# A change to a kernel

A Trainium2 kernel in raw Bass. Each change is traced through the code before it is run; then its result is given, and at the end why.

## The inputs

The reference program's inputs, by name, type and shape:

~~~text
L0_attn_a_x: float32 [1, 2048, 128]
L0_attn_a_w_qkv: float32 [384, 128]
L0_attn_a_w_out: float32 [128, 128]
L0_attn_b_ln_scale: float32 [128]
L0_attn_b_ln_bias: float32 [128]
L0_attn_b_Wq: float32 [128, 1024]
L0_attn_b_Wkv: float32 [128, 512]
L0_attn_b_qn_scale: float32 [64]
L0_attn_b_qn_bias: float32 [64]
L0_attn_b_kn_scale: float32 [64]
L0_attn_b_kn_bias: float32 [64]
L0_attn_b_Wout: float32 [1024, 128]
L0_ffn_Wqkv: float32 [6, 128, 3072]
L0_ffn_q_scale: float32 [6, 64]
L0_ffn_k_scale: float32 [6, 64]
L0_ffn_Wo: float32 [6, 1024, 128]
L0_ffn_ln_g: float32 [6, 128]
L0_ffn_ln_b: float32 [6, 128]
L0_ffn_W1: float32 [6, 128, 682]
L0_ffn_b1: float32 [6, 682]
L0_ffn_W2: float32 [6, 341, 128]
L0_ffn_b2: float32 [6, 128]
~~~

## The kernel

This version passes the check below. Parts that the changes do not touch are left out, as marked.

~~~python
from contextlib import ExitStack
import numpy as np
import concourse.bass as bass
from concourse import mybir
F32 = mybir.dt.float32
F32R = mybir.dt.float32r
BF16 = mybir.dt.bfloat16
ALU = mybir.AluOpType
ACT = mybir.ActivationFunctionType
AX = mybir.AxisListType
S = 2048
D = 128
NCH = S // 128
NB = S // 512
DEPTH = 6
H, DH = 16, 64
WIN = 32
INNER = H * DH
# ... lines 19 to 21 left out
START = 1
NEG = -1.0e30
def shape_constants():
# ... lines 25 to 38 left out
    half = np.arange(0, DH, 2, dtype=f)
# ... lines 40 to 58 left out
    cols = [hi_q * 1.0 - lo_q, lo_q * 1.0, hi_k * 1.0 - lo_k, lo_k * 1.0,
# ... lines 60 to 63 left out
    at, place = 0, {}
    for name, a in parts.items():
        place[name] = (at, a.shape[1])
        at += a.shape[1]
    return np.concatenate(list(parts.values()), 1), place
def build(nc, A, out, place, stages=("A", "S0", "B", "S1")):
    n_const = A["shape_constants"].shape[1]
    ctx = ExitStack()
    with ctx:
# ... lines 73 to 81 left out
        ident_b = sb("ident_b", [128, 128], BF16)
        mask_qk = sb("mask_qk", [128, 128], BF16)
# ... lines 84 to 91 left out
        normed = sb("normed", [128, S])
# ... lines 93 to 95 left out
        slot = [ctx.enter_context(nc.psum_tensor(f"slot{i}", [128, 1024], F32)) for i in range(4)]
# ... lines 97 to 102 left out
        wq_rows = sb("wq_rows", [128, 16, 32], F32, mem)
        wk_rows = sb("wk_rows", [128, 16, 32], F32, mem)
        wv_cols = sb("wv_cols", [128, D], F32, mem)
# ... lines 106 to 109 left out
        QH = [[sb(f"QH0{hh}", [128, S], F32R, mem) for hh in range(4)],
              [sb(f"QH1{hh}", [128, S], F32R, mem) for hh in range(4)]]
        Q4 = sb("Q4", [128, 2, 512], F32R, mem)
        KT = [sb(f"KT{i}", [128, S], F32R, mem) for i in range(2)]
        V4 = [sb(f"V4{i}", [128, NCH, 4, 32], F32, mem) for i in range(2)]
        part_max = sb("part_max", [128, NCH, 4, 4], F32, mem)
# ... lines 116 to 185 left out
        names = ("consts_in x_in wa_in setup_pool setup_dve setup_act xm_done "
# ... lines 187 to 198 left out
                 "wk_raw_in w2_in gate_b_in value_b_in ln_cols_in b2_in value_mm a_ispread a_apart").split()
# ... lines 200 to 261 left out
        def dve_affine(dve, idx, dst, g, bias):
            def finish(b, c, r):
                cols = slice(b * 512, b * 512 + 512)
                dve.tensor_tensor(dst[:, cols], c, r, ALU.mult).then_inc(s["ln_half"], 1)
                dve.wait_ge(s["ln_half"], START + idx * NB + b + 1)
                dve.tensor_scalar(dst[:, cols], dst[:, cols], g, bias, ALU.mult, ALU.add)\
# ... lines 268 to 275 left out
        CHUNKS = NCH * DEPTH
# ... lines 277 to 284 left out
        def read_steps(eng, call, step, longest):
            for k in range(NCH):
                step(0, CHUNKS * call, BLOCKS * call, k, 0, EVER)
            with eng.Fori(1, DEPTH) as L:
                for k in range(NCH):
                    step(L, L * NCH + CHUNKS * call, L * NB + BLOCKS * call, k, -EVER, EVER)
# ... lines 291 to 307 left out
        def sp_stack(sp, call):
# ... lines 309 to 317 left out
            def load_scales(layer):
                for j, name in enumerate(("q_scale", "k_scale")):
# ... lines 320 to 332 left out
            def load_w2(layer):
                for j, (a, n) in enumerate(FT):
                    sp.dma_start(W2[0:n, j, :], A["W2"][bass.ds(layer, 1), a:a + n, :].rearrange("a p n -> p (a n)"))\
                      .then_inc(s["w2_in"], 16)
            def load_b1(layer, i):
                for j, (a, n) in enumerate(FT):
                    sp.dma_start(b1[0:n, i, j:j + 1], A["b1"][bass.ds(layer, 1), i * DFF + a:i * DFF + a + n]
                                 .rearrange("a p -> p a")).then_inc(s["gate_b_in" if i else "value_b_in"], 16)
            def load_cols(layer):
                for j, name in enumerate(("ln_g", "ln_b")):
# ... lines 343 to 347 left out
            def window_values(g, c):
                par = c % 2
                sp.wait_ge(s["v_sb"], START + g + c + 1)
                sp.sem_inc(s["passed"], 1)
                sp.wait_ge(s["pv_mm"], START + (max(g + c - 1, 0) if isinstance(g, int) else g + c - 1))
                for x in range(2):
                    cols = slice(512 * x, 512 * x + 512)
                    for w in range(1, 4):
                        sp.dma_start(VW[par][64 * x:64 * x + 64, w, :], V[par][32 * w - 32:32 * w + 32, cols])\
                          .then_inc(s["vs_in"], 16)
                    sp.dma_start(VW[par][64 * x:64 * x + 32, 0, :], V[1 - par][96:128, cols])\
                      .then_inc(s["vs_in"], 16)
                    sp.dma_start(VW[par][64 * x + 32:64 * x + 64, 0, :], V[par][0:32, cols])\
                      .then_inc(s["vs_in"], 16)
            def layer(L, following, after):
                first = isinstance(L, int) and L == 0
                g, f = L * NCH + CHUNKS * call, L * NB + BLOCKS * call
# ... lines 365 to 368 left out
                for c in range(NCH):
                    if c == NCH - 1 and following is not None:
# ... lines 371 to 421 left out
        def pe_stack(pe, call):
            n0 = norms_before(call)
            def project_in(o, ring, third):
                for i in range(2):
                    cols = slice(third * INNER + i * 512, third * INNER + (i + 1) * 512)
                    out = o[:, i * 512:(i + 1) * 512]
                    pe.matmul(out, x_hi[ring][:, :], w_hi[:, cols], start=True, stop=False)
                    pe.matmul(out, x_hi[ring][:, :], w_lo[:, cols], start=False, stop=False)
                    mm = pe.matmul(out, x_lo[ring][:, :], w_hi[:, cols], start=False, stop=True)
# ... lines 431 to 435 left out
            def first_layer(o, i, j, a, m):
                return pe.matmul(o, W1[:, i * DFF + a:i * DFF + a + m], normed[:, 0:512], start=True, stop=True)
            def step(layer, g, f, k, lo, hi):
# ... lines 439 to 479 left out
                if c is not None:
                    if c % NCH == 0:
                        pe.wait_ge(s["wo_in"], START + 16 * (layer + DEPTH * call + c // NCH + 1))
# ... lines 483 to 517 left out
                if b is not None:
# ... lines 519 to 524 left out
                    for t, (j, a, m) in enumerate(VALUE_TILES):
# ... lines 526 to 548 left out
                if c is not None:
                    pe.wait_ge(s["pt_sb"], START + g + c + 1)
                    pe.wait_ge(s["vs_in"], START + VS * (g + c + 1))
                    pe.sem_inc(s["passed"], 1)
                    for h in range(H):
                        r = slice(64 * (h % 2), 64 * (h % 2) + 64)
# ... lines 555 to 562 left out
                if c is not None:
# ... lines 564 to 576 left out
                    first = 0 if c % NCH == 0 else 1
                    for i in range(2):
                        pe.matmul(slot[3][:, i * 512:(i + 1) * 512], ident_b[:, :],
                                  mask_win[:, first:first + 1, :].to_broadcast([128, 8, 2 * WIN]),
                                  start=True, stop=False, skip_group_check=True)
                    for h in range(H):
                        r = 64 * (h % 2)
                        col = (h % 2) * 512 + (h // 2) * 64
                        for w in range(4):
                            mm = pe.matmul(slot[3][32 * w:32 * w + 32, col:col + 64],
                                           qT[r:r + 64, h // 2, 32 * w:32 * w + 32],
                                           kT[r:r + 64, h // 2, 32 * w:32 * w + 64],
                                           start=False, stop=True, skip_group_check=True)
# ... lines 590 to 623 left out
        def act_stack(act, call):
# ... lines 625 to 634 left out
            def step(layer, g, f, k, lo, hi):
# ... lines 636 to 734 left out
                if b is not None:
# ... lines 736 to 738 left out
                    act.activation(normed[:, 0:512], normed[:, 0:512], ACT.Identity, scale=ffn_cols[:, 0:1],
# ... lines 740 to 744 left out
        def pool_stack(pool, call):
            n0 = norms_before(call)
            def rest_of_third(layer, nth, raw_w, i):
                cols = slice(i * INNER, (i + 1) * INNER)
                pool.wait_ge(s["w_hi_done"], START + third_of(call, layer, nth))
                pool.tensor_tensor(w_lo[:, cols], raw_w[:, :], w_hi[:, cols].bitcast(F32), ALU.subtract)\
                    .then_inc(s["w_lo_done"], 1)
            def sin_half(i, c, done):
                src = raw[i].rearrange("p (h x d) -> p h x d", h=H, x=2)
                dst = rot_sin[i].rearrange("p (h x d) -> p h x d", h=H, x=2)
                for x in range(2):
                    col = (c % NCH) * DH + 32 * x
# ... lines 757 to 762 left out
            def step(layer, g, f, k, lo, hi):
# ... lines 764 to 797 left out
                if b is not None:
                    pool.wait_ge(s["ln_eps"], START + n0 + f + b + 1)
                    col = slice(4 * (b % NB), 4 * (b % NB) + 4)
# ... lines 801 to 806 left out
        def tables_before(layer, c):
            if isinstance(layer, int):
                layer, c = layer + c // NCH, c % NCH
                return 4 if layer == 0 else 4 + 16 * (layer - 1) + 4 * (c // 4 + 1)
            return layer * 16 + 4 * (c // 4) - 8
        def dve_stack(dve, call):
# ... lines 813 to 816 left out
            def cos_half(i, c, done):
                col = (c % NCH) * DH
# ... lines 819 to 827 left out
            def step(layer, g, f, k, lo, hi):
# ... lines 829 to 831 left out
                if c is not None:
                    dve.wait_ge(s["s_mm"], START + g + c + 1)
                    dve.tensor_reduce(row_max[:, :], slot[3][:, :].rearrange("p (h k) -> p h k", h=H),
                                      AX.X, ALU.max).then_inc(s["max_done"], 1)
# ... lines 836 to 854 left out
                if c is not None:
                    dve.wait_ge(s["q_evac"], START + g + c + 1)
                    dve.tensor_reduce(norm2[0][:, :], heads(sq[0][:, :]), AX.X, ALU.add).then_inc(s["cq_done"], 1)
# ... lines 858 to 861 left out
                if b is not None:
                    dve.wait_ge(s["ln_var"], START + n0 + f + b + 1)
                    col = slice(4 * (b % NB), 4 * (b % NB) + 4)
# ... lines 865 to 873 left out
                if c is not None:
                    dve.wait_ge(s["probs_exp"], START + g + c + 1)
                    dve.tensor_reduce(row_sum[:, :], heads(probs[:, :]), AX.X, ALU.add).then_inc(s["sum_done"], 1)
# ... lines 877 to 882 left out
                if c is not None:
                    dve.wait_ge(s["y_mm"], START + g + c + 1)
                    t0 = (c % NCH) * 128
                    for p, o in ((slice(0, 64), 0), (slice(64, 128), 1)):
# ... lines 887 to 889 left out
                if b is not None:
# ... lines 891 to 893 left out
                    dve.tensor_tensor(normed[:, 0:512], centred[:, 0:512], slot[3][:, 0:512], ALU.mult)\
# ... lines 895 to 899 left out
                if c is not None:
                    dve.wait_ge(s["k_evac"], START + g + c + 1)
                    dve.tensor_reduce(norm2[1][:, :], heads(sq[1][:, :]), AX.X, ALU.add).then_inc(s["ck_done"], 1)
# ... lines 903 to 906 left out
                if b is not None and hi > 0:
# ... lines 908 to 911 left out
                    for i, name in enumerate(names_of):
                        col = slice((b % NB) * 4 * DH, (b % NB + 1) * 4 * DH)
# ... lines 914 to 924 left out
                if b is not None:
# ... lines 926 to 929 left out
                    for p, o in ((slice(0, 64), 0), (slice(64, 128), 1)):
                        cols = slice(t0 + o, t0 + o + 512)
                        dve.scalar_tensor_tensor(out=XA[p, cols], in0=slot[3][p, 512:1024], scalar=ffn_cols[p, 2:3],
                                                 in1=XB[p, cols], op0=ALU.add, op1=ALU.add).then_inc(s["f_done"], 1)
# ... lines 934 to 967 left out
            for i, name in enumerate(names_of):
                dve.tensor_tensor(rot[i][:, :].rearrange("p (c d) -> p c d", d=DH),
                                  const(name).rearrange("p (c d) -> p c d", d=DH),
                                  qk_scales[:, i:i + 1, :].to_broadcast([128, NCH, DH]), ALU.mult)\
                   .then_inc(s["tables_done"], 1)
            read_steps(dve, call, step, 11)
            for b in range(NB):
                dve.wait_ge(s["f_done"], START + 2 * (BLOCKS * (call + 1) - NB + b + 1))
                for p, o in ((slice(0, 64), 0), (slice(64, 128), 1)):
                    dve.tensor_tensor(XM[p, b * 512:b * 512 + 512], XM[p, b * 512:b * 512 + 512],
                                      XA[p, b * 512 + o:b * 512 + o + 512], ALU.add).then_inc(s["xm_done"], 1)
        A_ROWS = 24
        XM0 = 8 * ("S0" in stages)
# ... lines 981 to 999 stand in the diff
            return NB * (g + 1) + A_TURN[n] if n in A_TURN and g + 1 < A_GROUPS else None
        def turns_done(g, n):
# ... lines 1002 to 1008 left out
        def pool_setup(pool):
            pool.memset(minus_half[:, :], -0.5).then_inc(s["setup_pool"], 1)
            pool.memset(ones[:, :], 1.0).then_inc(s["setup_pool"], 1)
            for i in range(2):
                pool.memset(V4[i][:, :, :, :], 0.0).then_inc(s["setup_pool"], 1)
                for hh in range(4):
                    pool.memset(QH[i][hh][:, :].bitcast(F32), 0.0).then_inc(s["setup_pool"], 1)
# ... lines 1016 to 1019 left out
        def pe_setup(pe):
            pe.wait_ge(s["consts_in"], START + 16)
            pe.wait_ge(s["x_in"], START + 16)
            for c in range(NCH):
# ... lines 1024 to 1041 left out
        def dve_setup(dve):
            dve.memset(wq_rows[:, :, :], 0.0)
            dve.memset(wk_rows[:, :, :], 0.0)
# ... lines 1045 to 1053 left out
            dve.tensor_copy(ident_b[:, :], ident)
            dve.tensor_copy(mask_qk[:, :], const("mask_qk"))
# ... lines 1056 to 1060 left out
            for rep in range(3):
                rows = slice(AH * rep, AH * rep + AH)
                dve.tensor_scalar(wq_rows[:, :, rows], wt[:, 0], AH ** -0.5, None, ALU.mult)
                dve.tensor_copy(wk_rows[:, :, rows], wt[:, 1])
            dve.tensor_copy(wv_cols[:, :], slot[2][:, 256:384]).then_inc(s["setup_dve"], 1)
        def sp_first(sp):
            for m in range(NB * A_GROUPS):
                par, b, side = m // NB % 2, m % NB, m % 2
                sp.wait_ge(s["a_hi"], START + m + 1)
                sp.sem_inc(s["passed"], 1)
                sp.wait_ge(s["a_lo"], START + m + 1)
                for j, src in enumerate((neg_hi, neg_lo)):
# ... lines 1073 to 1075 left out
                sp.sem_inc(s["passed"], 1)
                sp.wait_ge(s["a_dma"], START + 128 * m)
                for hh in range(4):
                    for j in range(2):
                        r = 32 * hh + A_ROWS + j
# ... lines 1081 to 1127 stand in the diff
              .then_inc(s["a_nt"], 1)
        def pe_first(pe):
            pe_norm(pe, LN_A, lambda b: XM[:, b * 512:b * 512 + 512],
# ... lines 1131 to 1148 stand in the diff
                for e in range(2):
                    mm = pe.matmul(o[:, 512 * e + c0:512 * e + 512], KT[par][:, 128 * k:128 * k + 128],
                                   QH[par][2 * half + e][:, 512 * qb + c0:512 * qb + 512], start=True, stop=True)
                if k >= 4 * qb:
                    for e in range(2):
                        mm = pe.matmul(o[:, 512 * e + c0:512 * e + c0 + 128], ident_b[:, :], mask_kq[:, :],
                                       start=False, stop=True, skip_group_check=True)
                mm.then_inc(s["a_s"], 1)
            def values(at):
                g, n = A_ALL[at]
                qb, k = A_UNITS[n]
                c0 = max(0, 128 * (k - 4 * qb))
                if n == 0:
                    pe.wait_ge(s["a_vsb"], START + g + 1)
# ... lines 1163 to 1165 left out
                for hh in range(4):
                    mm = pe.matmul(slot[3][32 * hh:32 * hh + 32, c0:512], V4[g % 2][:, k, hh, :],
                                   Pa[(2 * at + hh // 2) % 4][:, 512 * (hh % 2) + c0:512 * (hh % 2) + 512],
                                   start=(k == 0), stop=(k >= 4 * qb), skip_group_check=True)
# ... lines 1170 to 1192 left out
            for at, (g, n) in enumerate(A_ALL):
                qb, k = A_UNITS[n]
                last, turned = NB * g + qb - 1, turn_beside(g, n)
                for half in range(2):
# ... lines 1197 to 1202 stand in the diff
                            sums(last)
                        if k == 2 and last >= 0:
                            spread(last)
                        if k == 3 and last >= 0:
                            project(last)
                        if turned is not None:
                            pe.wait_ge(s["a_yadd"], START + max(last + 1, 0))
# ... lines 1210 to 1224 stand in the diff
                act.activation(rounded[:, b % 2, :], slot[2][:, :], ACT.Copy).then_inc(s["a_round"], 1)
                act.wait_ge(s["a_round"], START + m + 1)
                act.activation(scaled[:, b % 2, 0:512], rounded[:, b % 2, 0:512].bitcast(F32), ACT.Copy,
                               scale=const("rows")[:, 0:1])
                act.activation(scaled[:, b % 2, 512:1024], rounded[:, b % 2, 512:1024].bitcast(F32),
                               ACT.Identity, scale=const("rows")[:, 2:3], bias=const("rows")[:, 4:5])\
                   .then_inc(s["a_scaled"], 1)
            if kind == "v":
                act.wait_ge(s["a_v"], START + g + 1)
                act.activation(V4[g % 2][:, :, :, 0:AH].rearrange("p k h d -> p (k h) d"),
                               slot[2][:, 0:512].rearrange("p (x d) -> p x d", d=AH), ACT.Copy)\
                   .then_inc(s["a_vsb"], 1)
        def act_turn(act, m):
            act.wait_ge(s["a_nt"], START + m + 1)
            act.wait_ge(s["a_rows"], START + 32 * m)
            act.activation(neg_hi[:, :], slot[3][0:16, 512:640], ACT.Copy, scale=-1.0).then_inc(s["a_hi"], 1)
# ... lines 1241 to 1250 stand in the diff
                act.activation(Oa[:, :], slot[3][:, 0:512], ACT.Copy).then_inc(s["a_osb"], 1)
            for at, (g, n) in enumerate(A_ALL):
                qb, k = A_UNITS[n]
                c0 = max(0, 128 * (k - 4 * qb))
                for half in range(2):
                    act.wait_ge(s["a_s"], START + 2 * at + half + 1)
                    if at >= 2:
                        act.wait_ge(s["a_pv"], START + at - 1)
                    act.activation(Pa[(2 * at + half) % 4].rearrange("p (e q) -> p e q", e=2)[:, :, c0:512],
                                   slot[half][:, :].rearrange("p (e q) -> p e q", e=2)[:, :, c0:512],
                                   ACT.Exp).then_inc(s["a_exp"], 1)
                    if half:
                        if k == 0 and at:
                            take_output(NB * g + qb - 1)
# ... lines 1265 to 1277 stand in the diff
                dve.scalar_tensor_tensor(out=Q4[:, b % 2, :], in0=slot[2][:, 0:512], scalar=const("rows")[:, 1:2],
                                         in1=scaled[:, b % 2, 0:512], op0=ALU.mult, op1=ALU.add)
                dve.scalar_tensor_tensor(out=KT[par][:, cols], in0=slot[2][:, 512:1024],
# ... lines 1281 to 1292 stand in the diff
            for hh in range(4):
                r = slice(32 * hh, 32 * hh + 32)
                ins = pool.tensor_copy(QH[g % 2][hh][r, 512 * b:512 * b + 512], Q4[r, b % 2, :].bitcast(F32))
            ins.then_inc(s["a_apart"], 1)
        def pool_first(pool):
            pool_norm(pool, LN_A)
            for m in range(NB * A_GROUPS):
# ... lines 1300 to 1307 stand in the diff
            dve.wait_ge(s["a_hi"], START + m + 1)
            dve.scalar_tensor_tensor(out=neg_lo[:, :], in0=slot[3][0:16, 512:640], scalar=-1.0,
                                     in1=neg_hi[:, :].bitcast(F32), op0=ALU.mult, op1=ALU.subtract)\
               .then_inc(s["a_lo"], 1)
        def dve_first(dve):
            dve.wait_ge(s["setup_act"], START + 2)
# ... lines 1314 to 1324 stand in the diff
            def scale(last):
                dve.wait_ge(s["a_ispread"], START + last + 1)
                dve.tensor_tensor(On[:, :], Oa[:, :], slot[3][:, 512:1024], ALU.mult).then_inc(s["a_on"], 1)
            def add(last):
                dve.wait_ge(s["a_y"], START + last + 1)
                cols = slice(512 * (last % NB), 512 * (last % NB) + 512)
                dve.tensor_tensor(XM[:, cols], XM[:, cols], slot[3][:, 512:1024], ALU.add).then_inc(s["a_yadd"], 1)
# ... lines 1332 to 1339 stand in the diff
                            scale(last)
                        if k == 3 and last >= 0:
                            add(last)
                        if turned is not None:
# ... lines 1344 to 1351 stand in the diff
        def xm_ready(eng, call):
            if call == 0:
                eng.wait_ge(s["a_yadd"], START + (16 if "A" in stages else 0))
# ... lines 1355 to 1364 left out
        def dve_into(dve, call):
            n = ln_into(call)
            xm_ready(dve, call)
            def finish(b, c, r):
                dve.wait_ge(s["stack_in"], START + 8 * call)
                for p, o in ((slice(0, 64), 0), (slice(64, 128), 1)):
# ... lines 1371 to 1379 left out
        def sp_grouped(sp):
# ... lines 1381 to 1384 left out
            for j, name in enumerate(("b_ln_scale", "b_ln_bias")):
                sp.dma_start(b_cols[:, j:j + 1], A[name].rearrange("(p a) -> p a", a=1)).then_inc(s["wb_in"], 16)
            for j, name in enumerate(("qn_scale", "qn_bias", "kn_scale", "kn_bias")):
# ... lines 1388 to 1390 left out
            for m in range(PAIRS * NB):
                par, b, side = m // NB % 2, m % NB, m % 2
                sp.wait_ge(s["b_his"], START + m + 1)
                sp.sem_inc(s["passed"], 1)
                sp.wait_ge(s["b_los"], START + m + 1)
                for j, src in enumerate((b_hi, b_lo)):
# ... lines 1397 to 1399 left out
                sp.sem_inc(s["passed"], 1)
                sp.wait_ge(s["b_dma"], START + 64 * m)
                for hh in range(2):
                    for j in range(2):
                        sp.dma_start(QB[par][hh][64 + j:65 + j, 512 * b:512 * b + 512].bitcast(F32),
# ... lines 1405 to 1429 left out
        def norms_before_window(p, w):
            t = 2 * NB
            for q in range(FIRST, PAIRS):
                for x in range(NB):
                    if (q, x) < (p, w):
                        t += sum(h is not None for h in heads_beside(q, x))
# ... lines 1436 to 1443 left out
        def columns_of(head):
            r = nth(head) % 4
            return slice(512 * r, 512 * r + 512)
        def block_columns(b):
            return slice(512 * b, 512 * b + 512)
        def pe_head(pe, head, o):
            kind, i, b = head
            if kind == "q":
# ... lines 1452 to 1474 left out
        def act_head_high(act, head):
            kind, i, b = head
            normed_r, cols = normed[:, columns_of(head)], block_columns(b)
            col = 4 if kind == "k" else 2
# ... lines 1479 to 1482 left out
            if kind == "k":
                act.activation(KA[i % 2][:, cols], normed_r, ACT.Copy).then_inc(s["b_khi"], 1)
            else:
                for hh in range(2):
                    for q in (QA, QB):
                        act.activation(q[i % 2][hh][0:64, cols], normed_r[64 * hh:64 * hh + 64, :], ACT.Copy)\
# ... lines 1489 to 1494 left out
        def pool_no_maxima(pool, pair, b):
            for hh in range(2):
                pool.memset(QB[pair % 2][hh][64:66, block_columns(b)].bitcast(F32), 0.0).then_inc(s["b_zero"], 1)
                pool.wait_ge(s["b_zero"], START + 2 * (NB * pair + b) + hh + 1)
                pool.sem_inc(s["passed"], 1)
# ... lines 1500 to 1503 left out
        def dve_head_scale(dve, head, o):
            cols = columns_of(head)
            dve.wait_ge(s["ln_bc"], norms_to(head))
            dve.wait_ge(s["ln_centred"], norms_to(head))
            dve.tensor_tensor(normed[:, cols], centred[:, cols], o, ALU.mult).then_inc(s["ln_half"], 1)
        def dve_head_low(dve, head, both=(0, 1)):
            kind, i, b = head
            normed_r, cols = normed[:, columns_of(head)], block_columns(b)
            if kind == "k":
                dve.wait_ge(s["b_khi"], START + NB * i + b + 1)
                dve.tensor_tensor(KB[i % 2][0:64, cols], normed_r[0:64, :], KA[i % 2][0:64, cols].bitcast(F32),
                                  ALU.subtract).then_inc(s["b_klo"], 1)
            else:
                for hh in both:
                    dve.wait_ge(s["b_qhi"], START + 4 * (NB * i + b) + 2 * hh + 2)
                    dve.tensor_tensor(QA[i % 2][hh][64:128, cols], normed_r[64 * hh:64 * hh + 64, :],
                                      QA[i % 2][hh][0:64, cols].bitcast(F32), ALU.subtract).then_inc(s["b_qlo"], 1)
        def pe_max_unit(pe, pair, n, o, ring):
            i, hh, u = n // 4, n // 2 % 2, n % 2
            par, kv = pair % 2, pair // 2 % 2
            if n % 16 == 0:
                done = NB * pair + n // 16 + 1
# ... lines 1526 to 1528 left out
            if n == 0:
                pe.wait_ge(s["b_klo"], START + NB * (pair // 2 + 1))
            at = B_UNITS * pair + n - ring
            for x, a in enumerate((0, 512)):
                cols = slice(1024 * u + a, 1024 * u + a + 512)
                if at >= 0 and (ring == 1 or pair == 0):
                    pe.wait_ge(s["b_max"], START + 2 * at + x + 1)
                pe.matmul(o[:, a:a + 512], QA[par][hh][:, 128 * i:128 * i + 128], KA[kv][:, cols],
                          start=True, stop=False)
                pe.matmul(o[:, a:a + 512], QB[par][hh][:, 128 * i:128 * i + 128], KB[kv][:, cols],
                          start=False, stop=True).then_inc(s["b_s1"], 1)
        def pe_beside(pe, p, n):
# ... lines 1541 to 1555 left out
            if k == 9:
                if second:
                    pe.wait_ge(s["ln_square"], norms_to(second))
                elif first:
# ... lines 1560 to 1579 left out
            if k == 13:
                if m is not None:
                    pe.wait_ge(s["b_los"], START + m + 1)
                elif second:
# ... lines 1584 to 1587 left out
            if k == 14 and v:
                if first:
                    pe.wait_ge(s["ln_half"], norms_to(first))
                kv, half = v
                for x in range(8):
                    t0 = 1024 * half + 128 * x
# ... lines 1594 to 1596 left out
            if k == 15:
                if v:
                    pe.wait_ge(s["b_vsb"], START + 2 * v[0] + v[1] + 1)
                elif first:
# ... lines 1601 to 1608 left out
        def pe_grouped(pe):
            pe_norm(pe, LN_B, lambda b: XM[:, b * 512:b * 512 + 512],
                    lambda b: pe.wait_ge(s["xm_done"], START + XM0))
            pe_norm(pe, LN_B + 1, lambda b: normed[:, b * 512:b * 512 + 512],
# ... lines 1613 to 1615 left out
            for heads in (HEADS[0:NB], HEADS[NB:2 * NB]):
                for b, head in enumerate(heads):
# ... lines 1618 to 1620 left out
                for b, head in enumerate(heads):
                    pe.wait_ge(s["ln_square"], norms_to(head))
                    pe_head_variance(pe, head, slot[b][:, 512:1024])
                for b, head in enumerate(heads):
# ... lines 1625 to 1631 left out
            def scores(p, n):
                at = B_UNITS * p + n
                qb, k, par, kv = n // 16, n % 16, p % 2, p // 2 % 2
# ... lines 1635 to 1639 left out
                for hh in range(2):
                    pe.matmul(o[:, 512 * hh:512 * hh + 512], KA[kv][:, 128 * k:128 * k + 128],
                              QA[par][hh][:, 512 * qb:512 * qb + 512], start=True, stop=False)
                    mm = pe.matmul(o[:, 512 * hh:512 * hh + 512], KB[kv][:, 128 * k:128 * k + 128],
                                   QB[par][hh][:, 512 * qb:512 * qb + 512], start=False, stop=True)
                mm.then_inc(s["b_s"], 1)
            def values(at):
# ... lines 1647 to 1652 left out
                for hh in range(2):
                    mm = pe.matmul(slot[3][64 * hh:64 * hh + 64, 0:512], Vb[p // 2 % 2][:, k, :],
                                   Pb[:, at % B_RING, 512 * hh:512 * hh + 512], start=(k == 0), stop=(k == 15),
                                   skip_group_check=True)
                mm.then_inc(s["b_pv"], 1)
            def sums(last):
# ... lines 1659 to 1661 left out
                for hh in range(2):
                    mm = pe.matmul(slot[3][64 * hh:64 * hh + 64, 512:1024], ones[:, 0:64],
                                   b_sum[:, last % 2, 512 * hh:512 * hh + 512], start=True, stop=True,
                                   skip_group_check=True)
# ... lines 1666 to 1687 left out
        def act_beside(act, p, n, before):
# ... lines 1689 to 1699 left out
            if before and k == 14 and v:
                kv, half = v
                act.wait_ge(s["b_v"], START + 2 * kv + half + 1)
                act.activation(Vb[kv % 2][:, 8 * half:8 * half + 8, :].rearrange("p k d -> p (k d)"), HEAD, ACT.Copy)\
# ... lines 1704 to 1739 left out
        def pool_beside(pool, p, n):
# ... lines 1741 to 1744 left out
            if k == 12 and second:
                pool_head(pool, second)
                pool.wait_ge(s["ln_pow"], norms_to(second))
                pool.sem_inc(s["passed"], 1)
                pool_no_maxima(pool, second[1], second[2])
        def pool_grouped(pool):
# ... lines 1751 to 1753 left out
            pool.sem_inc(s["passed"], 1)
# ... lines 1755 to 1775 left out
        def dve_max_unit(dve, pair, n, o):
            for x in range(2):
                u = 2 * (n % 2) + x
                dve.wait_ge(s["b_s1"], START + 2 * (B_UNITS * pair + n) + x + 1)
                dve.tensor_reduce(b_pmax[:, n // 2, u:u + 1], o[:, 512 * x:512 * x + 512], AX.X, ALU.max)\
                   .then_inc(s["b_max"], 1)
        def dve_combine(dve, m):
            rows = slice(8 * (m % NB), 8 * (m % NB) + 8)
            dve.wait_ge(s["b_max"], START + 32 * (m + 1))
            dve.tensor_reduce(b_nmax[:, rows].rearrange("p (h i) -> p i h", h=2),
                              b_pmax[:, rows, :].rearrange("p (i h) u -> p i h u", h=2), AX.X, ALU.max)\
# ... lines 1787 to 1818 left out
        def invert(dve, last, j):
            if j == 0:
                dve.wait_ge(s["b_lsum"], START + last + 1)
            cols = slice(128 * j, 128 * j + 128)
            dve.reciprocal(b_inv[:, cols], slot[3][:, 512 + 128 * j:640 + 128 * j]).then_inc(s["b_invd"], 1)
# ... lines 1824 to 1828 left out
        def add(dve, last):
            dve.wait_ge(s["b_y"], START + last + 1)
            cols = block_columns(last % NB)
            dve.tensor_tensor(XM[:, cols], XM[:, cols], HEAD, ALU.add).then_inc(s["b_yadd"], 1)
        def dve_grouped(dve):
# ... lines 1834 to 1842 left out
            dve_norm(dve, LN_B, 1e-5, dve_plain(dve, LN_B, normed))
# ... lines 1844 to 1848 left out
            for m, w in parts:
                dve.tensor_reduce(m, w, AX.X, ALU.add).then_inc(s["wsum_done"], 1)
# ... lines 1851 to 1859 left out
            for heads in (HEADS[0:NB], HEADS[NB:2 * NB]):
                for b, head in enumerate(heads):
                    dve_head_eps(dve, head, slot[b][:, 512:1024])
                for b, head in enumerate(heads):
                    dve_head_scale(dve, head, slot[b][:, 512:1024])
                for b, head in enumerate(heads):
# ... lines 1866 to 1880 left out
        def final_ready(eng):
            if "S1" in stages:
                eng.wait_ge(s["xm_done"], START + 16)
            elif "B" in stages:
                eng.wait_ge(s["b_yadd"], START + 32)
            elif "S0" in stages:
# ... lines 1887 to 1889 left out
        def pe_out(pe):
            final_ready(pe)
            for c in range(NCH):
# ... lines 1893 to 1912 left out
        def _(sp):
# ... lines 1914 to 1927 left out
        def _(pool):
# ... lines 1929 to 1941 left out
        def _(act):
# ... lines 1943 to 1959 left out
        def _(dve):
# ... lines 1961 to 1973 left out
        def _(pe):
# ... lines 1975 to 1994 left out
def kernel(**inputs):
# ... lines 1996 to 1999 left out
    table, place = shape_constants()
# ... lines 2001 to 2003 left out
    A = {k[3:]: nc.dram_tensor(k, a.shape, mybir.dt.from_np(a.dtype), kind="ExternalInput").ap()
         for k, a in arrays.items()}
    out = nc.dram_tensor("out", (1, S, D), F32, kind="ExternalOutput").ap()
    build(nc, A, out, place)
    r = run_bass_kernel_spmd(nc, [arrays], core_ids=[0])
    return r.results[0]["out"]
~~~

## The check

Each version is built for the chip and then run in the instruction-level simulator with its race detector on. The run must end, and the outputs must be finite and agree with the reference within bounds. A version can fail by a data race, a semaphore race, a deadlock, NaN or inf, wrong values, a read of memory that it has not written, or a refusal by the build. The simulator fills memory that was never written with NaN and refuses most reads of bytes that still belong to an earlier tile. The race detector takes semaphore waits and drains, with what follows from them, as order. Queue order serves between TensorE's matmuls and transposes, except in the row-tile case below; on another engine it does not order a compute instruction's write after an earlier compute instruction's read, whatever the distance. It also counts as data races, when nothing orders them, two engines on one PSUM bank and 32-partition quadrant, reads included; two matmuls from different row tiles of one tiling mode into one bank and quadrant; and two Pool instructions in which different Q7 cores both read or both write the same 16 partitions, the cores being counted from each operand's start partition. A wait on an engine's compute instruction covers its earlier compute instructions. Most reads of SBUF or PSUM bytes last written under another tensor's name are refused, padding included.

## Change 1, to the kernel above

~~~diff
--- before.py
+++ after.py
@@ -981,19 +981,27 @@
         A_GROUPS = 4
         A_UNITS = [(qb, k) for qb in range(NB) for k in range(4 * qb + 4)]
         A_ALL = [(g, n) for g in range(A_GROUPS) for n in range(len(A_UNITS))]
-        A_PAIRS = [("qk", 0), ("v",)]
+        A_ITEMS = []
         for b_ in range(NB):
+            A_ITEMS += [("qk", b_), ("rest",), ("rest",), ("split", b_)]
+            if b_ == 0:
+                A_ITEMS += [("v",), ("rest",)]
             if b_:
-                A_PAIRS.append(("qk", b_))
-            A_PAIRS += [("max", i, u, hp) for i in range(4 * b_, 4 * b_ + 4) for u in range(b_ + 1) for hp in range(2)]
-        A_TILES = 2 * sum(pair[0] == "max" for pair in A_PAIRS)
+                A_ITEMS += [("max", i, u, hh) for i in range(4 * b_ - 4, 4 * b_) for u in range(b_) for hh in range(4)]
+        A_ITEMS += [("max", i, u, hh) for i in range(12, 16) for u in range(NB) for hh in range(4)]
+        A_TILES = sum(item[0] == "max" for item in A_ITEMS)
         A_TURN = {11: 0, 17: 1, 29: 2}
-        A_TURN_ALONE = {14: 0, 31: 1, 56: 2}
-        def pairs_beside(n, half):
-            at, of = 2 * n + half, 2 * len(A_UNITS)
-            return range(-(-len(A_PAIRS) * at // of), -(-len(A_PAIRS) * (at + 1) // of))
+        A_LAST = [max(j for j, item in enumerate(A_ITEMS) if item[0] == "max" and item[1] // 4 == b) for b in range(NB)]
+        A_TURN_ALONE = {A_LAST[b] + 12: b for b in range(3)}
+        def items_beside(n, place):
+            at, of = 4 * n + place, 4 * len(A_UNITS)
+            return range(-(-len(A_ITEMS) * at // of), -(-len(A_ITEMS) * (at + 1) // of))
         def tiles_before(g, j):
-            return A_TILES * g + 2 * sum(pair[0] == "max" for pair in A_PAIRS[:j])
+            return A_TILES * g + sum(item[0] == "max" for item in A_ITEMS[:j])
+        def bank_of(g, tile):
+            if g == 0:
+                return slot[tile // 2 % 2][:, 512 * (tile % 2):512 * (tile % 2) + 512]
+            return slot[2][:, 512 * (tile % 2):512 * (tile % 2) + 512]
         def turn_beside(g, n):
             if n == 9:
                 return NB * g + NB - 1
@@ -1081,47 +1089,51 @@
                         sp.dma_start(QH[par][hh][r:r + 1, 512 * b:512 * b + 512].bitcast(F32),
                                      rows_dram[j:j + 1, 16 * side + 4 * hh:16 * side + 4 * hh + 4, :]
                                      .rearrange("a i t -> a (i t)")).then_inc(s["a_dma"], 16)
-        def pe_pair(pe, g, j):
-            kind, par = A_PAIRS[j][0], g % 2
-            last_g, last_j = (g, j - 1) if j else (g - 1, len(A_PAIRS) - 1)
-            last = A_PAIRS[last_j]
-            if kind == "max":
-                _, i, u, hp = A_PAIRS[j]
-                if last[0] != "max":
-                    pe.wait_ge(s["a_split"], START + NB * g + i // 4 + 1)
-                    pe.wait_ge(s["a_apart"], START + NB * g + i // 4 + 1)
+        def pe_item(pe, g, j):
+            item, par = A_ITEMS[j], g % 2
+            if item[0] == "max":
+                _, i, u, hh = item
+                b, tile = i // 4, tiles_before(g, j)
+                passed = [x[1] for x in A_ITEMS[max(j - 6, 0):j] if x[0] == "split"]
+                if u == 0 and hh == 0 and i % 4 == 0:
+                    pe.wait_ge(s["a_split"], START + NB * g + b + 1)
+                    pe.wait_ge(s["a_apart"], START + NB * g + b + 1)
+                if g == 0:
+                    if tile >= 4:
+                        pe.wait_ge(s["a_max"], START + tile - 3)
+                elif passed:
+                    pe.wait_ge(s["a_split"], START + NB * g + passed[-1] + 1)
+                    pe.wait_ge(s["a_max"], START + tile - 1)
+                else:
+                    pe.wait_ge(s["a_max"], START + tile - 1)
                 width = min(512, 128 * (i + 1) - 512 * u)
-                for e in range(2):
-                    if last[0] == "max":
-                        pe.wait_ge(s["a_max"], START + tiles_before(g, j) - 1 + e)
-                    elif last[0] == "v":
-                        pe.wait_ge(s["a_vsb"], START + g + 1)
-                    mm = pe.matmul(slot[2][:, 512 * e:512 * e + width], QH[par][2 * hp + e][:, 128 * i:128 * i + 128],
-                                   KT[par][:, 512 * u:512 * u + width], start=True, stop=True)
-                    if u < i // 4:
-                        mm.then_inc(s["a_s1"], 1)
-                if u == i // 4:
-                    for e in range(2):
-                        pe.matmul(slot[2][:, 512 * e + width - 128:512 * e + width], ident_b[:, :], mask_qk[:, :],
-                                  start=False, stop=True, skip_group_check=True).then_inc(s["a_s1"], 1)
-            else:
-                if last_g >= 0:
-                    if last[0] == "max":
-                        pe.wait_ge(s["a_max"], START + tiles_before(g, j))
-                    else:
-                        pe.wait_ge(s["a_split"], START + NB * g + 1)
-                if kind == "qk":
-                    cols = slice(512 * A_PAIRS[j][1], 512 * A_PAIRS[j][1] + 512)
-                    for e, w in enumerate((wq_rows, wk_rows)):
-                        mm = pe.matmul(slot[2][:, 512 * e:512 * e + 512],
-                                       w[:, 4 * g:4 * g + 4, :].rearrange("p h r -> p (h r)"), normed[:, cols],
-                                       start=True, stop=True)
-                    mm.then_inc(s["a_qk"], 1)
-                else:
-                    for k in range(NCH):
-                        mm = pe.matmul(slot[2][:, 32 * k:32 * k + 32], normed[:, k * 128:k * 128 + 128],
-                                       wv_cols[:, 32 * g:32 * g + 32], start=True, stop=True)
-                    mm.then_inc(s["a_v"], 1)
+                o = bank_of(g, tile)
+                mm = pe.matmul(o[:, 0:width], QH[par][hh][:, 128 * i:128 * i + 128],
+                               KT[par][:, 512 * u:512 * u + width], start=True, stop=True)
+                if u == b:
+                    mm = pe.matmul(o[:, width - 128:width], ident_b[:, :], mask_qk[:, :],
+                                   start=False, stop=True, skip_group_check=True)
+                mm.then_inc(s["a_s1"], 1)
+            if item[0] == "qk":
+                b = item[1]
+                cols = slice(512 * b, 512 * b + 512)
+                if g:
+                    pe.wait_ge(s["a_max"], START + tiles_before(g, j))
+                if b == 1:
+                    pe.wait_ge(s["a_vsb"], START + g + 1)
+                elif g == 0 and b:
+                    pe.wait_ge(s["a_split"], START + b)
+                for e, w in enumerate((wq_rows, wk_rows)):
+                    mm = pe.matmul(slot[2][:, 512 * e:512 * e + 512],
+                                   w[:, 4 * g:4 * g + 4, :].rearrange("p h r -> p (h r)"), normed[:, cols],
+                                   start=True, stop=True)
+                mm.then_inc(s["a_qk"], 1)
+            if item[0] == "v":
+                pe.wait_ge(s["a_split"], START + NB * g + 1)
+                for k in range(NCH):
+                    mm = pe.matmul(slot[2][:, 32 * k:32 * k + 32], normed[:, k * 128:k * 128 + 128],
+                                   wv_cols[:, 32 * g:32 * g + 32], start=True, stop=True)
+                mm.then_inc(s["a_v"], 1)
         def pe_turn(pe, m):
             pe.wait_ge(s["a_comb"], START + m + 1)
             pe.transpose(slot[3][0:16, 512:640], neg_max[:, 16 * (m % NB):16 * (m % NB) + 16], ident)\
@@ -1131,18 +1143,20 @@
                     lambda b: (pe.wait_ge(s["setup_act"], START + 3), pe.wait_ge(s["setup_dve"], START + 3),
                                pe.wait_ge(s["setup_pool"], START + SETUP_POOL)))
             pe.wait_ge(s["ln_done"], START + NB)
-            for j in range(len(A_PAIRS)):
+            for j in range(len(A_ITEMS)):
                 if j in A_TURN_ALONE:
                     if A_TURN_ALONE[j]:
                         pe.wait_ge(s["a_lo"], START + A_TURN_ALONE[j])
                     pe_turn(pe, A_TURN_ALONE[j])
-                pe_pair(pe, 0, j)
+                pe_item(pe, 0, j)
             def scores(at, half):
                 g, n = A_ALL[at]
                 qb, k = A_UNITS[n]
                 c0, par = max(0, 128 * (k - 4 * qb)), g % 2
                 if at:
                     pe.wait_ge(s["a_exp"], START + 2 * at + half - 1)
+                else:
+                    pe.wait_ge(s["a_max"], START + A_TILES)
                 if k == 0 and half == 0:
                     pe.wait_ge(s["a_dma"], START + 128 * (NB * g + qb + 1))
                 o = slot[half]
@@ -1197,6 +1211,9 @@
                     if at + 1 < len(A_ALL):
                         scores(at + 1, half)
                     if half:
+                        if g + 1 < A_GROUPS:
+                            for j in items_beside(n, 1):
+                                pe_item(pe, g + 1, j)
                         values(at)
                         if k == 1 and last >= 0:
                             pe.wait_ge(s["a_lo"], START + turns_done(g, n))
@@ -1210,15 +1227,16 @@
                             pe.wait_ge(s["a_lo"], START + turned)
                             pe_turn(pe, turned)
                     if g + 1 < A_GROUPS:
-                        for j in pairs_beside(n, half):
-                            pe_pair(pe, g + 1, j)
+                        for place in ((0,), (2, 3))[half]:
+                            for j in items_beside(n, place):
+                                pe_item(pe, g + 1, j)
             sums(NB * A_GROUPS - 1)
             spread(NB * A_GROUPS - 1)
             project(NB * A_GROUPS - 1)
-        def act_pair(act, g, j):
-            kind = A_PAIRS[j][0]
+        def act_item(act, g, j):
+            kind = A_ITEMS[j][0]
             if kind == "qk":
-                b = A_PAIRS[j][1]
+                b = A_ITEMS[j][1]
                 m = NB * g + b
                 act.wait_ge(s["a_qk"], START + m + 1)
                 act.wait_ge(s["a_split"], START + max(m - 1, 0))
@@ -1241,10 +1259,10 @@
         def act_first(act):
             act.wait_ge(s["setup_pool"], START + SETUP_POOL)
             act_norm(act, LN_A)
-            for j in range(len(A_PAIRS)):
+            for j in range(len(A_ITEMS)):
                 if j in A_TURN_ALONE:
                     act_turn(act, A_TURN_ALONE[j])
-                act_pair(act, 0, j)
+                act_item(act, 0, j)
             def take_output(last):
                 act.wait_ge(s["a_pv"], START + len(A_UNITS) * (last // NB) + sum(4 * q + 4 for q in range(last % NB + 1)))
                 act.wait_ge(s["a_on"], START + last)
@@ -1265,13 +1283,14 @@
                         if turn_beside(g, n) is not None:
                             act_turn(act, turn_beside(g, n))
                     if g + 1 < A_GROUPS:
-                        for j in pairs_beside(n, half):
-                            act_pair(act, g + 1, j)
+                        for place in ((0,), (1, 2, 3))[half]:
+                            for j in items_beside(n, place):
+                                act_item(act, g + 1, j)
             take_output(NB * A_GROUPS - 1)
-        def dve_pair(dve, g, j):
-            kind, par = A_PAIRS[j][0], g % 2
-            if kind == "qk":
-                b = A_PAIRS[j][1]
+        def dve_item(dve, g, j):
+            kind, par = A_ITEMS[j][0], g % 2
+            if kind == "split":
+                b = A_ITEMS[j][1]
                 cols = slice(b * 512, b * 512 + 512)
                 dve.wait_ge(s["a_scaled"], START + NB * g + b + 1)
                 dve.wait_ge(s["a_apart"], START + max(NB * g + b - 1, 0))
@@ -1281,12 +1300,11 @@
                                          scalar=const("rows")[:, 3:4], in1=scaled[:, b % 2, 512:1024],
                                          op0=ALU.mult, op1=ALU.add).then_inc(s["a_split"], 1)
             if kind == "max":
-                _, i, u, hp = A_PAIRS[j]
-                width = min(512, 128 * (i + 1) - 512 * u)
-                for e in range(2):
-                    dve.wait_ge(s["a_s1"], START + tiles_before(g, j) + e + 1)
-                    dve.tensor_reduce(part_max[:, i, 2 * hp + e, u:u + 1], slot[2][:, 512 * e:512 * e + width],
-                                      AX.X, ALU.max).then_inc(s["a_max"], 1)
+                _, i, u, hh = A_ITEMS[j]
+                tile, width = tiles_before(g, j), min(512, 128 * (i + 1) - 512 * u)
+                dve.wait_ge(s["a_s1"], START + tile + 1)
+                dve.tensor_reduce(part_max[:, i, hh, u:u + 1], bank_of(g, tile)[:, 0:width], AX.X, ALU.max)\
+                   .then_inc(s["a_max"], 1)
         def pool_apart(pool, m):
             g, b = m // NB, m % NB
             pool.wait_ge(s["a_split"], START + m + 1)
@@ -1300,8 +1318,7 @@
                 pool_apart(pool, m)
         def dve_block_maxima(dve, m):
             b = m % NB
-            ends = max(j for j, pair in enumerate(A_PAIRS) if pair[0] == "max" and pair[1] // 4 == b) + 1
-            dve.wait_ge(s["a_max"], START + tiles_before(m // NB, ends))
+            dve.wait_ge(s["a_max"], START + tiles_before(m // NB, A_LAST[b] + 1))
             dve.tensor_reduce(neg_max[:, 16 * b:16 * b + 16].rearrange("p (h i) -> p i h", h=4),
                               part_max[:, 4 * b:4 * b + 4, :, 0:b + 1], AX.X, ALU.max).then_inc(s["a_comb"], 1)
         def dve_turn(dve, m):
@@ -1314,11 +1331,11 @@
             dve_norm(dve, LN_A, 1e-5, dve_plain(dve, LN_A, normed))
             dve.wait_ge(s["setup_act"], START + 3)
             dve.wait_ge(s["setup_dve"], START + 3)
-            for j in range(len(A_PAIRS)):
+            for j in range(len(A_ITEMS)):
                 if j in A_TURN_ALONE:
                     dve_block_maxima(dve, A_TURN_ALONE[j])
                     dve_turn(dve, A_TURN_ALONE[j])
-                dve_pair(dve, 0, j)
+                dve_item(dve, 0, j)
             def invert(last):
                 dve.wait_ge(s["a_bc"], START + last + 1)
                 dve.reciprocal(sum_inv[:, :], slot[3][:, 512:528]).then_inc(s["a_inv"], 1)
@@ -1332,8 +1349,8 @@
             for at, (g, n) in enumerate(A_ALL):
                 qb, k = A_UNITS[n]
                 last, turned = NB * g + qb - 1, turn_beside(g, n)
-                for half in range(2):
-                    if half:
+                for place in range(4):
+                    if place == 2:
                         if k == 1 and last >= 0:
                             invert(last)
                         if k == 2 and last >= 0:
@@ -1344,8 +1361,8 @@
                             dve_block_maxima(dve, turned)
                             dve_turn(dve, turned)
                     if g + 1 < A_GROUPS:
-                        for j in pairs_beside(n, half):
-                            dve_pair(dve, g + 1, j)
+                        for j in items_beside(n, place):
+                            dve_item(dve, g + 1, j)
             invert(NB * A_GROUPS - 1)
             scale(NB * A_GROUPS - 1)
             add(NB * A_GROUPS - 1)
~~~

### Trace

1. The diff, hunk by hunk.
 - Tables: `A_PAIRS` becomes `A_ITEMS` (qk, rest, split, v, max). `A_TILES`, `A_LAST`, `A_TURN_ALONE`, `items_beside` and `bank_of` are new or changed.
 - `pe_item`: single-tile maxima. In group 0 they use `slot[0]` and `slot[1]`, later the two banks of `slot[2]`. It touches `a_split`, `a_apart`, `a_max`, `a_vsb`, `a_s1`, `a_qk`, `a_v`.
 - `pe_first`: the alone loop, a new `a_max` wait in `scores` at `at == 0`, and place 1 before `values(at)`.
 - `act_item`: places 0, then 1 to 3. Its qk and v bodies keep their waits.
 - `dve_item`: split apart from qk, one max tile per item. Specials sit at place 2.
 - `dve_block_maxima`: takes its count from `A_LAST`.

2. Indices. qk0 is 0, split0 3, v 4, qk1 6, split1 9, maxima of block 0 are 10 to 25. Then qk2 26, split2 29, block 1 is 30 to 61, qk3 62, split3 65, block 2 is 66 to 113, block 3 is 114 to 177. That is 178 items and 16+32+48+64 = 160 tiles. The old count was 2 * 80 = 160, so `A_TILES` agrees. `A_LAST` = [25, 61, 113, 177]; the alone turns fall at 37, 73, 125, all inside the loop.

3. Group 0 banks. Tile t uses one of four banks in `slot[0]` and `slot[1]`; t+4 returns to it. `pe.wait_ge(s["a_max"], START + tile - 3)` at tile 4 asks for 1, so tile 0 has been reduced; at tile 159 it asks for 156, so tile 155 has been. Are tiles 0 to 3 safe without a wait, given the norm's use of those slots? The first max waits `a_split` 1, a DVE increment after `dve_norm`, reached through `a_scaled` from ACT after `act_norm`. Both possible PSUM readers are covered.

4. Group 0 `slot[2]`. qk0 follows `ln_done`, `setup_dve` and `setup_act`, as in the old first pair. The v item waits `a_split` 1, so both halves of qk0 have been read (ACT read them before `a_scaled`). qk1 waits `a_vsb` 1 for the bank that v used. qk2 waits `a_split` 2 and qk3 waits 3 through `START + b`. Each earlier reader is closed.

5. Scores take over `slot[0]` and `slot[1]`. For `at == 0` the new line waits `START + A_TILES`, all 160 reductions. Later units wait for the exp of the same slot. The hand-over holds.

6. Groups 1 to 3 in `slot[2]`. Tile t waits `a_max` ≥ t-1, meaning t-2, the last tile in that bank, is done. After a split the banks hold qk data instead. At j = 10 the window 4 to 9 has split1, so the wait is `a_split` 4g+2; j = 30 waits 4g+3; j = 66 waits 4g+4. Block 3 starts at 114 with no split near, and only tiles precede it. qk waits `a_max` for `tiles_before(g, j)`: 160g for b = 0 and 1, 160g+16 for b = 2, 160g+48 for b = 3. For group 1, qk0 follows group 0's split3, which DVE issued before its later maxima, so 160 covers it. v waits `a_split` 4g+1. No bank is shared by two unordered engines.

7. Operands of the maxima. QH block b is written by Pool after `a_split`, KT columns up to 512(b+1) by DVE. The first tile of block b waits `a_split` and `a_apart` at 4g+b+1. Does split b+1 running ahead harm anything? It writes other KT columns and `Q4[(b+1) % 2]`, and waits `a_apart` ≥ m-1, so copy m-2 has finished. ACT's `a_split` ≥ m-1 frees `scaled` and `rounded`. Old-group readers of QH and KT, two groups back, are PE instructions before the `a_qk` that ACT awaits. A TensorE completion there is attached to the matmul, which the Trainium skill's PSUM page calls a sound completion signal.

8. `part_max` reuse. Is the write by group g+1 ordered after the combine's read on DVE? The combine increments `a_comb`, PE's transpose waits it, ACT waits `a_nt`, and `dve_turn` waits `a_hi`, before any later DVE maximum. The combine itself waits its tiles: 16, 48, 96, 160 per group. This closes.

9. Turns beside the units. Places advance 178/160 = 1.1125 items. By place 2 of n = 11 items below ceil(51.175) = 52 are done, past 25. At n = 17 it is 78, past 61. At n = 29 it is 132, past 113. Block 3 is turned at n = 9 of its own group, when next-group items have reached only 43, so `part_max` rows 12 to 15 are untouched.

10. Deadlock in group 0. PE's qk1 needs v's copy on ACT, which follows only qk0 there. DVE's split1 precedes tile 0, and needs qk1, already issued at item 6. At 37 PE has issued tiles up to 22, DVE has reduced them, then `a_comb`, transpose, `act_turn` (ACT's qk3 is later at 62), `a_lo`. No cycle.

11. Deadlock beside, where place 1 stands before `values(at)` on PE but after `act_turn` on ACT. Trips: n = 0 has j 0,1 / 2 / 3 / 4; n = 1 has 5 / 6 / 7 / 8; n = 2 has 9,10 / 11. v at n = 0 place 3 needs split0 at DVE place 2, which needs ACT place 0. qk1 at n = 1 place 1 needs ACT's v from n = 0. Tile 0 at n = 2 place 0 needs split1, behind `invert` at n = 1, whose `sums` PE issued after its n = 1 values. qk2 is n = 5 place 3, with split2 and j = 30 at n = 6 place 2; DVE's `scale` there awaits `spread`, which PE issues before place 2. qk3 is n = 13 place 3, split3 n = 14 place 2, j = 66 place 3.

12. Could a place-1 item at a turning unit need ACT work behind `act_turn`? Place 1 holds j = 42, 51, 77, 131 at n = 9, 11, 17, 29: all maxima with no split in the window, needing DVE tiles two back, which DVE reduces before its place-2 specials. The suspicion closes on `a_max` ≥ tile-1.

13. Other waits. `a_s1` now increments once per tile after the optional mask matmul, in tile order, and DVE waits tile+1. Each semaphore keeps its incrementing engines. The mask accumulates on columns the first matmul just wrote, within one bank, as the PSUM page of the Trainium skill requires. Operand widths are 128 to 512 fp32, legal for a bank. Lines 1170 to 1192 are left out; nothing printed there depends on removed names.

14. Weighing. No fault was found. The riskiest new access is group 1's first tiles over qk data in `slot[2]`, closed by the `passed` wait on `a_split`; next is scores over group 0's max banks, closed by `a_max` ≥ 160. The forecast is a pass, with a small remainder for the unprinted lines.

Verdict before the run: it passes the check (chance of passing: 90 in 100).

### Result

The version passed the check. It also gave the right result on a Trainium2 chip.

## Why change 1 passed

A near version failed with a data race:

~~~text
PsumBankConflict: PSUM bank conflict (core 0): PE WRITE(slot0) and the earlier DVE READ(slot0) both use PSUM bank 0, partitions 0-31, and nothing orders them: the earlier instruction is DVE instruction #201 and engine PE is only synchronized with DVE instructions through #200.
Prior Instruction I-18468 : DVE TensorReduce wait:S[a_s1]>=158 out=[dt.float32@part_max_set+243:[[256, 128], [1, 1]]] in=[dt.float32@slot0_set:[[1024, 128], [1, 512]]] op=AluOpType.max axis=AxisListType.X  update:S[a_max]++1
[cut]
~~~

From that version to this one:

~~~diff
--- before.py
+++ after.py
@@ -1156,4 +1156,6 @@
                 if at:
                     pe.wait_ge(s["a_exp"], START + 2 * at + half - 1)
+                else:
+                    pe.wait_ge(s["a_max"], START + A_TILES)
                 if k == 0 and half == 0:
                     pe.wait_ge(s["a_dma"], START + 128 * (NB * g + qb + 1))
@@ -1282,5 +1284,5 @@
                             act_turn(act, turn_beside(g, n))
                     if g + 1 < A_GROUPS:
-                        for place in ((0, 1), (2, 3))[half]:
+                        for place in ((0,), (1, 2, 3))[half]:
                             for j in items_beside(n, place):
                                 act_item(act, g + 1, j)
~~~

The easiest place to break is where group 0's maxima hand `slot[0]` and `slot[1]` to the scores. `bank_of` now puts group 0's tiles there. PE's last maxima tile, 159, waits only for `START + tile - 3` = `START + 156`, so PE knows tiles 0 to 155 are reduced. At `at == 0` the `a_exp` wait is skipped, and the `a_dma` wait asks only for block 0's rows.

The near version lacked `pe.wait_ge(s["a_max"], START + A_TILES)`. Its message names a DVE `TensorReduce` waiting `a_s1` >= 158. With `START` = 1 this is tile 156, and 156 // 2 % 2 = 0 with an even tile gives bank 0 of `slot0`. PE is synchronized through DVE #200 and the reduction is #201, which fits a last wait covering tile 155. The PE writer is likely the first score matmul, `slot[half]` with `half` 0 and `e` 0; the message does not give its id. The other hunk, which moves ACT's place 1 behind the second `exp`, touches neither access of this message. By the code it removes a separate wait cycle: at n = 1 ACT would wait for qk1, which PE issues only after `scores(at + 1, 1)`, and that waits for the `exp` that ACT had still to issue. No run shown here reports that cycle.

The new line waits for all 160 reductions before either score slot is written. Two rules decide. The message's: PE and DVE on one bank and the same partitions need an order. The PSUM page of the Trainium skill's: the chip raises an error there rather than stalling.

The trace in hindsight. The forecast was right. Step 5 decided it: "the new line waits `START + A_TILES`, all 160 reductions" is the line the near version lacked, and step 3's last wait, tile 155 done, is the gap that its message shows. Recounted: 178 items, 160 tiles, alone turns at 37, 73 and 125, and the place ranges from 178/160 all agree.



Step 3's claim about the norm's earlier use of the slots rests on left-out lines of the norm; the pass agrees with it. The pass also settles, for the simulator, the doubt about deadlock in steps 10 to 12 and the unprinted lines that step 13 set aside. The right result on the chip is stated separately.

To carry over. When a change moves a ring of PSUM tiles into banks that a later phase writes, check that the later phase's first write waits for every read of the ring, since the ring's own waits stop short by its depth.
